# A change to a kernel

A Trainium2 kernel in Tile for eight cores. Each change is traced through the code before it is run; then its result is given, and at the end why.

## The kernel

This version passes the check below. Parts that the changes do not touch are left out, as marked.

~~~python
from concourse import mybir, bass
from concourse.libnrt import (
    TRN2_NUM_CORES_PER_NODE,
    PhysicalAddress,
    get_dma_mask_from_physical,
    logical_to_physical_core_id,
)
from concourse.masks import make_identity
DBG = False
F32 = mybir.dt.float32
BF = mybir.dt.bfloat16
ACT = mybir.ActivationFunctionType
ALU = mybir.AluOpType
AX = mybir.AxisListType
NODE = TRN2_NUM_CORES_PER_NODE
# ... lines 16 to 22 stand in the diff
        "L1_ffn_weight1": (("core_a", "core_b", "hbm"), None, None),
        "L1_ffn_weight2": (("core_a", "core_b", "hbm"), None, None),
    }
def _phys(node_id_4):
    return [logical_to_physical_core_id(lg, node_id_4, trn_type="TRN2") for lg in range(NODE)]
def _engines(ps, pd, taken, count):
    free = get_dma_mask_from_physical(ps, pd) & ~taken
    mine = [e for e in range(16) if free >> e & 1][:count]
    assert len(mine) == count, (ps, pd, taken)
    return sum(1 << e for e in mine)
def exchange(tc, sends, outs, n_wait, stream=None):
    nc = tc.nc
    arms_alike = _phys(0) == _phys(1)
    with tc.collective(replica_groups=GROUPS, shared_outs=outs, sems=2, stream=stream) as cc:
        passed = cc.remote_sem_update_broadcast(cc.sems[1]).ins
        for arm in tc.SwitchCoreId([mybir.EngineType.Pool], n=NODE if arms_alike else 4 * NODE):
            phys = _phys(arm.node_id_4 & 1)
            me = arm.logical % 8
            ps = phys[arm.logical]
            taken, trs = 0, []
            for peer, src, dst, count in sends(me):
                pd = phys[arm.logical - me + peer]
                pa = PhysicalAddress.from_phys(pd)
                eng = _engines(ps, pd, taken, count)
                taken |= eng
                trs.append(
                    bass.RemoteDMATransfer(
                        dma_engine_mask=eng,
                        srcs=[src],
                        dsts=[bass.Dst(dst, rid=pa.rid, pnc=pa.pnc, write_sem=cc.sems[0].sem)],
                        alu_op=bass.HOSTGEN_ALU_COPY,
                    )
                )
            if trs:
                cc.remote_dma_fused(trs)
            n = n_wait(me) if callable(n_wait) else n_wait
            if callable(n_wait) and n:
                cc.wait_inc(cc.sems[0], n, acquire=outs)
        if not callable(n_wait):
            cc.wait_inc(cc.sems[0], n_wait, acquire=outs)
        cc.wait_inc(cc.sems[1], passed.remote_sem_inc(), acquire=outs)
def kernel(tc, ins, outs):
    nc = tc.nc
    V, S, G, T = nc.vector, nc.scalar, nc.gpsimd, nc.tensor
    out = outs[0]
    pid = nc.partition_id()
    half = pid % 2
    dbg = {}
    def dump(name, ap):
        if not DBG:
            return
        d = nc.dram_tensor("dbg_" + name, list(ap.shape), ap.dtype)
        nc.sync.dma_start(out=d[tuple(slice(None) for _ in ap.shape)], in_=ap)
    from contextlib import ExitStack
    es = ExitStack()
    with es:
        cst = es.enter_context(tc.sbuf_pool(name="cst", bufs=1))
        wts = es.enter_context(tc.sbuf_pool(name="wts", bufs=1))
        identf = cst.tile([128, 128], F32, name="identf")
        make_identity(nc, identf[:])
        ident = cst.tile([128, 128], BF, name="ident")
        V.tensor_copy(ident[:], identf[:])
        jm = cst.tile([128, 128], BF, name="jm")
        V.memset(jm[:], 1.0 / 128)
        cen = cst.tile([128, 128], BF, name="cen")
        V.tensor_scalar(cen[:], identf[:], -1.0 / 128, None, ALU.add)
        jm2 = cst.tile([128, 128], BF, name="jm2")
        V.memset(jm2[:], 1.0 / 256)
        jn2 = cst.tile([128, 128], BF, name="jn2")
        V.memset(jn2[:], -1.0 / 256)
        cen2 = cst.tile([128, 128], BF, name="cen2")
# ... lines 94 to 123 stand in the diff
        gam = load("gam", [128, 1], ins["L0_ffn_gamma"].rearrange("(c o) -> c o", o=1))
        bet = load("bet", [128, 1], ins["L0_ffn_beta"].rearrange("(c o) -> c o", o=1))
# ... lines 126 to 149 stand in the diff
        alog_b = wts.tile([128, 4, 16], BF, name="alog_b")
        ds_b = wts.tile([128, 4], BF, name="ds_b")
        al = ins["L1_conv_A_logs"].rearrange("(k d) n -> k d n", k=4)
# ... lines 153 to 162 stand in the diff
        gw_n = load("gw_n", [64, 128], ins["L1_ffn_gate_w"][:, :])
        gb_b = load("gb_b", [64, 1], ins["L1_ffn_gate_b"].rearrange("(c o) -> c o", o=1))
# ... lines 165 to 175 stand in the diff
            t = wts.tile(shape, F32, name=name)
            V.tensor_copy(t[:], src)
            return t
        bout = tofp("bout", bout_b[:], [128, 1])
        gamf = tofp("gamf", gam[:], [128, 1])
        betf = tofp("betf", bet[:], [128, 1])
        cwf = tofp("cwf", cw_b[:], [128, 2, 9])
        cbf = tofp("cbf", cb_b[:], [128, 2])
        dtbf = tofp("dtbf", dtb_b[:], [128, 4])
# ... lines 185 to 187 left out
        Am = wts.tile([128, 4, 16], F32, name="Am")
        WT = wts.tile([128, 128], BF, name="WT")
        VT = wts.tile([128, 128], BF, name="VT")
        winT = wts.tile([128, 4, 128], BF, name="winT")
        wbcT = wts.tile([128, 2, 128], BF, name="wbcT")
        wrT = wts.tile([128, 2, 32], BF, name="wrT")
        wdtT = wts.tile([32, 4, 128], BF, name="wdtT")
        woT = wts.tile([128, 2, 128], BF, name="woT")
        gwT = wts.tile([128, 64], BF, name="gwT")
# ... lines 197 to 330 stand in the diff
                cc.wait_inc(recv, inc, acquire=[stats[:]])
            tot = p2.tile([128, 2], F32, name="tot")
            V.tensor_reduce(tot[:], stats[:].rearrange("p r f -> p f r"), AX.X, ALU.add)
            V.tensor_scalar(tot[:], tot[:], 0.125, None, ALU.mult)
            mm = p2.tile([128, 4], F32, name="mm")
            V.tensor_tensor(mm[:, 0:1], tot[:, 0:1], tot[:, 0:1], ALU.mult)
            V.tensor_tensor(mm[:, 1:2], tot[:, 1:2], mm[:, 0:1], ALU.subtract)
            V.tensor_scalar(mm[:, 1:2], mm[:, 1:2], 0.0, None, ALU.max)
            S.activation(mm[:, 1:2], mm[:, 1:2], ACT.Ln, bias=eps5[:])
            S.activation(mm[:, 1:2], mm[:, 1:2], ACT.Exp, scale=-0.5)
# ... lines 341 to 369 stand in the diff
            dts = [p3.tile([128, L], BF, name=f"dt{k}") for k in range(4)]
# ... lines 371 to 379 stand in the diff
                    pad = pa_.tile([128, 66, 66], BF, name="pad")
                    G.memset(pad[:], 0.0)
                    for t in range(9):
                        G.tensor_scalar(dgc[:, b, t, :], ident[:], cwf[:, b, t:t + 1], None, ALU.mult)
                    for c in range(8):
                        pi = ps.tile([128, 512], F32, name="pi", tag="b")
                        T.matmul(pi[:], winT[:, b, :], xn3[:, 512 * c:512 * c + 512], start=True, stop=True)
                        V.tensor_copy(pad[:, 1 + 8 * c:9 + 8 * c, 1:65], pi[:].rearrange("p (a b) -> p a b", a=8))
                    for c in range(8):
                        pi = ps.tile([128, 512], F32, name="pcv", tag="b")
                        for t in range(9):
                            dy, dx = t // 3, t % 3
                            T.matmul(pi[:], dgc[:, b, t, :], pad[:, 8 * c + dy:8 * c + dy + 8, dx:dx + 64], start=t == 0, stop=t == 8)
                        S.activation(xc[:, 512 * c:512 * c + 512], pi[:], ACT.Silu, bias=cbf[:, b:b + 1])
                BCs = pa_.tile([128, L], BF, name="BCs")
                dr = pa_.tile([32, L], BF, name="dr")
                BCt = BCs[:].rearrange("p (w h) -> p h w", h=64)
                for c in range(8):
                    sl = slice(512 * c, 512 * c + 512)
                    pi = ps.tile([128, 512], F32, name="pbc", tag="b")
                    T.matmul(pi[:], wbcT[:, 0, :], xc0[:, sl], start=True, stop=False)
                    T.matmul(pi[:], wbcT[:, 1, :], xc1[:, sl], start=False, stop=True)
                    piv = pi[:].rearrange("p (a b) -> p a b", a=8)
                    for k in range(4):
                        rs = slice(32 * k, 32 * k + 32)
                        if k % 2 == 0:
                            V.tensor_copy(BCs[rs, sl], pi[rs, :])
# ... lines 407 to 415 left out
                for k in range(4):
                    dv = dts[k][:].rearrange("p (w h) -> p h w", h=64)
                    for c in range(8):
                        sl = slice(512 * c, 512 * c + 512)
# ... lines 420 to 426 left out
            with tc.psum_pool(name="psY", bufs=1) as ps, tc.sbuf_pool(name="p3b", bufs=1) as pb:
                yp = [ps.tile([128, 512], F32, name=f"yp{c}") for c in range(8)]
                first = True
                for k in (0, 2, 1, 3):
                    for n in range(16):
# ... lines 432 to 435 left out
                        nc.sync.dma_start(out=Cb[:], in_=bcd[r + 16:r + 17, :].to_broadcast([128, L]))
                        carry = None
                        for hc in ((0, 1) if k < 2 else (1, 0)):
                            cs = slice(H * hc, H * hc + H)
                            a = pb.tile([128, H], F32, name="a", bufs=2)
                            S.activation(a[:], dts[k][:, cs], ACT.Exp, scale=Am[:, k, n:n + 1])
                            bt = pb.tile([128, H], BF, name="bt", bufs=2)
                            V.tensor_tensor(bt[:], dtu[k][:, cs], Bb[:, cs], ALU.mult)
                            hh = pb.tile([128, H], BF, name="hh", bufs=2)
                            hC = pb.tile([128, H], BF, name="hC", bufs=2)
                            if k < 2:
                                V.tensor_tensor_scan(hh[:], a[:], bt[:], 0.0 if carry is None else carry[:, H - 1:H], ALU.mult, ALU.add)
                            else:
                                V.tensor_tensor_scan(hh[:, ::-1], a[:, ::-1], bt[:, ::-1], 0.0 if carry is None else carry[:, 0:1], ALU.mult, ALU.add)
                            carry = hh
                            G.tensor_tensor(hC[:], hh[:], Cb[:, cs], ALU.mult)
                            hv = hC[:].rearrange("p (w h) -> p h w", h=64)
                            for c in range(8) if k % 2 else range(4 * hc, 4 * hc + 4):
                                if k % 2 == 0:
                                    T.matmul(yp[c][:], ident[:], hC[:, 512 * c - H * hc:512 * c - H * hc + 512], start=first, stop=False)
                                else:
                                    ov = yp[c][:].rearrange("p (h w) -> p h w", w=64)[:, :, 32 * hc:32 * hc + 32]
                                    T.matmul(ov, ident[:], hv[:, 8 * c:8 * c + 8, :], start=False, stop=False)
                        first = False
                for c in range(8):
                    T.matmul(yp[c][:], dgD[:], xc0[:, 512 * c:512 * c + 512], start=False, stop=True)
                    yflat = ysb[:].rearrange("p a b -> p (a b)")
                    S.activation(yflat[:, 512 * c:512 * c + 512], yp[c][:], ACT.Copy)
        dump("y", ysb[:])
# ... lines 465 to 471 stand in the diff
            tn4 = p4.tile([128, H], BF, name="tn4")
            lg = p4.tile([64, H], F32, name="lg")
            ostage = p4.tile([128, 16, 128], BF, name="ostage")
            with tc.psum_pool(name="ps4", bufs=8) as ps, tc.sbuf_pool(name="p4a", bufs=1) as pa_:
                sz = [pa_.tile([128, H], BF, name=f"sz{b}") for b in range(2)]
                for b in range(2):
                    for c in range(4):
                        sl = slice(512 * c, 512 * c + 512)
                        pz = ps.tile([128, 512], F32, name="pz", tag="b")
                        T.matmul(pz[:], winT[:, 2 + b, :], xn3own[:, sl], start=True, stop=True)
                        S.activation(sz[b][:, sl], pz[:], ACT.Silu)
                for c in range(4):
                    sl = slice(512 * c, 512 * c + 512)
                    pcs, sqs = [], []
                    for b in range(2):
                        pc = ps.tile([128, 512], F32, name="pc", tag="b")
                        T.matmul(pc[:], cen2[:], yf[:, b, sl], start=True, stop=False)
                        T.matmul(pc[:], jn2[:], yf[:, 1 - b, sl], start=False, stop=True)
                        sq = pa_.tile([128, 512], BF, name="sq4", bufs=4)
                        S.activation(sq[:], pc[:], ACT.Square)
                        pcs.append(pc)
                        sqs.append(sq)
                    pv = ps.tile([128, 512], F32, name="pv", tag="b")
                    T.matmul(pv[:], jm2[:], sqs[0][:], start=True, stop=False)
                    T.matmul(pv[:], jm2[:], sqs[1][:], start=False, stop=True)
                    lnv = pa_.tile([128, 512], F32, name="lnv", bufs=2)
                    S.activation(lnv[:], pv[:], ACT.Ln, bias=eps5[:])
                    S.activation(lnv[:], lnv[:], ACT.Exp, scale=-0.5)
# ... lines 500 to 508 left out
                for c in range(4):
                    sl = slice(512 * c, 512 * c + 512)
# ... lines 511 to 544 left out
            with tc.psum_pool(name="ps5", bufs=1) as ps, tc.sbuf_pool(name="p5a", bufs=1) as pa_:
                pp = ps.tile([128, 64], F32, name="pp")
                for j in range(16):
                    js = slice(128 * j, 128 * j + 128)
                    pt = ps.tile([128, 192], F32, name="pt", bufs=3)
# ... lines 550 to 558 left out
                with tc.collective(replica_groups=GROUPS, shared_outs=[pin[:]], sems=1) as cc:
                    (recv,) = cc.sems
                    inc = cc.remote_dma_broadcast_einops(pin[:], pooled[:].rearrange("p (s e) -> p s e", s=8), remote_sem=recv, rearrange="R p S e -> S p R e")
# ... lines 562 to 582 left out
                with tc.collective(replica_groups=GROUPS, shared_outs=[oR[:]], sems=1) as cc:
                    (recv,) = cc.sems
                    inc = cc.remote_dma_broadcast_einops(oR[:], oS[:], remote_sem=recv, rearrange="R p S e -> S p R e")
# ... lines 586 to 606 left out
            with tc.If(pid == 0):
                for r in range(8):
                    eng = nc.sync if r % 2 else nc.scalar
                    eng.dma_start(out=of[2048 * r:2048 * r + 2048, :].rearrange("(j p) c -> p j c", p=128), in_=oall[:, r, :, :])
~~~

## The check

Each version is built for the chip and then run in the instruction-level simulator with its race detector on. The run must end, and the outputs must be finite and agree with the reference within bounds. A version can fail by a data race, a semaphore race, a deadlock, NaN or inf, wrong values, a read of memory that it has not written, or a refusal by the build. The simulator fills memory that was never written with NaN and refuses most reads of bytes that still belong to an earlier tile. Tile gives a tile its slot at its first write; tiles of one tag take their slots in the order in which the code first writes them, while other ready work may be reordered; a deadlock over slots is found when the kernel is built.

## Change 1, to the kernel above

~~~diff
--- before.py
+++ after.py
@@ -16,7 +16,9 @@
 GROUPS = [list(range(8))]
 L = 4096
 H = 2048
-NJ = 10
+NJ = 8
+SCORE_MAX = 60.0
+GAIN_MAX = 1.1
 def input_shard_spec():
     return {
         "x": (("core_a", "core_b"), None, None, None),
@@ -94,30 +96,40 @@
         V.tensor_scalar(cen2[:], identf[:], -1.0 / 256, None, ALU.add)
         ones = cst.tile([128, 128], BF, name="ones")
         V.memset(ones[:], 1.0)
+        onef = cst.tile([128, 1], F32, name="onef")
+        V.memset(onef[:], 1.0)
         eps5 = cst.tile([128, 1], F32, name="eps5")
         V.memset(eps5[:], 1e-5)
         eps6 = cst.tile([128, 1], F32, name="eps6")
         V.memset(eps6[:], 1e-6)
         def load(name, shape, src, eng=None, dtype=BF):
             t = wts.tile(shape, dtype, name=name)
-            (eng or nc.gpsimd).dma_start(out=t[:], in_=src)
+            (eng or nc.sync).dma_start(out=t[:], in_=src)
             return t
-        xf = ins["x"].rearrange("b h w c -> (b h w) c")
         big = es.enter_context(tc.sbuf_pool(name="big", bufs=1))
-        x2 = big.tile([128, L], BF, name="x2")
+        yf2 = big.tile([128, 2, H], BF, name="yf2")
+        yf = yf2[:]
         x2own = big.tile([128, H], BF, name="x2own")
         xn3own = big.tile([128, H], BF, name="xn3own")
         ysb = big.tile([128, 2, H], BF, name="ysb")
-        yf = x2[:].rearrange("p (a b) -> p a b", a=2)
         es12 = es.enter_context(ExitStack())
         bx1 = es12.enter_context(tc.sbuf_pool(name="bx1", bufs=1))
         x1 = bx1.tile([128, 2, H], BF, name="x1")
-        es1 = es12.enter_context(ExitStack())
-        bxa = es1.enter_context(tc.sbuf_pool(name="bxa", bufs=1))
-        xT = bxa.tile([128, 2, H], BF, name="xT")
-        x1own = bxa.tile([128, H], BF, name="x1own")
+        x1own = bx1.tile([128, H], BF, name="x1own")
+        xT = bx1.tile([128, H], BF, name="xT")
+        xtok = bx1.tile([128, 32, 128], BF, name="xtok")
+        xf = ins["x"].rearrange("b h w c -> (b h w) c")
+        for g in range(4):
+            eng = nc.scalar if g % 2 else nc.sync
+            base = half * H if g < 2 else H - half * H
+            eng.dma_start(out=xtok[:, 8 * g:8 * g + 8, :], in_=xf[bass.ds(base + 1024 * (g % 2), 1024), :].rearrange("(j p) c -> p j c", p=128))
+        hm2 = cst.tile([128, 2], F32, name="hm2")
+        V.memset(hm2[:, 0:1], -30000.0)
+        V.memset(hm2[:, 1:2], 0.0)
+        hmask = cst.tile([128, 1], F32, name="hmask")
         wqkv = load("wqkv", [128, 384], ins["L0_conv_w_qkv"][:, :], nc.sync)
-        wout = load("wout", [128, 128], ins["L0_conv_w_out"][:, :], nc.sync)
+        nc.sync.dma_start(out=hmask[:], in_=hm2[:, bass.ds(half, 1)])
+        wout = load("wout", [128, 128], ins["L0_conv_w_out"][:, :])
         bout_b = load("bout_b", [128, 1], ins["L0_conv_b_out"].rearrange("(c o) -> c o", o=1))
         Wn = load("Wn", [128, 128], ins["L0_ffn_W"][:, :])
         Vn = load("Vn", [128, 128], ins["L0_ffn_V"][:, :])
@@ -126,24 +138,24 @@
         dOwn = bass.ds(half * 128, 128)
         dOth = bass.ds(128 - half * 128, 128)
         win_n = wts.tile([128, 4, 128], BF, name="win_n")
-        G.dma_start(out=win_n[:, 0, :], in_=ins["L1_conv_in_proj_w"][dOwn, :])
-        G.dma_start(out=win_n[:, 1, :], in_=ins["L1_conv_in_proj_w"][dOth, :])
-        G.dma_start(out=win_n[:, 2:4, :], in_=ins["L1_conv_in_proj_w"][256:512, :].rearrange("(b p) c -> p b c", p=128))
+        nc.sync.dma_start(out=win_n[:, 0, :], in_=ins["L1_conv_in_proj_w"][dOwn, :])
+        nc.sync.dma_start(out=win_n[:, 1, :], in_=ins["L1_conv_in_proj_w"][dOth, :])
+        nc.sync.dma_start(out=win_n[:, 2:4, :], in_=ins["L1_conv_in_proj_w"][256:512, :].rearrange("(b p) c -> p b c", p=128))
         cw_f = ins["L1_conv_conv_w"].rearrange("d o a b -> d (o a b)")
         cw_b = wts.tile([128, 2, 9], BF, name="cw_b")
-        G.dma_start(out=cw_b[:, 0, :], in_=cw_f[dOwn, :])
-        G.dma_start(out=cw_b[:, 1, :], in_=cw_f[dOth, :])
+        nc.sync.dma_start(out=cw_b[:, 0, :], in_=cw_f[dOwn, :])
+        nc.sync.dma_start(out=cw_b[:, 1, :], in_=cw_f[dOth, :])
         cb_s = ins["L1_conv_conv_b"].rearrange("(c o) -> c o", o=1)
         cb_b = wts.tile([128, 2], BF, name="cb_b")
-        G.dma_start(out=cb_b[:, 0:1], in_=cb_s[dOwn, :])
-        G.dma_start(out=cb_b[:, 1:2], in_=cb_s[dOth, :])
+        nc.sync.dma_start(out=cb_b[:, 0:1], in_=cb_s[dOwn, :])
+        nc.sync.dma_start(out=cb_b[:, 1:2], in_=cb_s[dOth, :])
         xp = ins["L1_conv_x_proj_w"]
         wbc_n = wts.tile([128, 2, 128], BF, name="wbc_n")
         wr_n = wts.tile([32, 2, 128], BF, name="wr_n")
         for k in range(4):
             for i, dd in enumerate((dOwn, dOth)):
-                G.dma_start(out=wbc_n[32 * k:32 * k + 32, i, :], in_=xp[k, 8:40, dd])
-                G.dma_start(out=wr_n[8 * k:8 * k + 8, i, :], in_=xp[k, 0:8, dd])
+                nc.sync.dma_start(out=wbc_n[32 * k:32 * k + 32, i, :], in_=xp[k, 8:40, dd])
+                nc.sync.dma_start(out=wr_n[8 * k:8 * k + 8, i, :], in_=xp[k, 0:8, dd])
         wdt_n = wts.tile([128, 4, 4, 8], BF, name="wdt_n")
         V.memset(wdt_n[:], 0.0)
         dtb_b = wts.tile([128, 4], BF, name="dtb_b")
@@ -153,10 +165,10 @@
         dsr = ins["L1_conv_Ds"].rearrange("(k d o) -> k d o", k=4, o=1)
         dtbr = ins["L1_conv_dt_proj_b"].rearrange("k (d o) -> k d o", o=1)
         for k in range(4):
-            G.dma_start(out=wdt_n[:, k, k, :], in_=ins["L1_conv_dt_proj_w"][k, dOwn, :])
-            G.dma_start(out=dtb_b[:, k:k + 1], in_=dtbr[k, dOwn, :])
-            G.dma_start(out=alog_b[:, k, :], in_=al[k, dOwn, :])
-            G.dma_start(out=ds_b[:, k:k + 1], in_=dsr[k, dOwn, :])
+            nc.sync.dma_start(out=wdt_n[:, k, k, :], in_=ins["L1_conv_dt_proj_w"][k, dOwn, :])
+            nc.sync.dma_start(out=dtb_b[:, k:k + 1], in_=dtbr[k, dOwn, :])
+            nc.sync.dma_start(out=alog_b[:, k, :], in_=al[k, dOwn, :])
+            nc.sync.dma_start(out=ds_b[:, k:k + 1], in_=dsr[k, dOwn, :])
         ng_b = load("ng_b", [128, 2], ins["L1_conv_norm_g"].rearrange("(b p) -> p b", p=128))
         nb_b = load("nb_b", [128, 2], ins["L1_conv_norm_b"].rearrange("(b p) -> p b", p=128))
         wo_n = load("wo_n", [128, 256], ins["L1_conv_out_proj_w"][:, :])
@@ -165,11 +177,11 @@
         w1 = load("w1", [128, 8, 512], ins["L1_ffn_weight1"][:, 0:128, :].rearrange("e d h -> d e h"))
         w1b_n = wts.tile([32, 128], BF, name="w1b_n")
         for e in range(8):
-            G.dma_start(out=w1b_n[4 * e:4 * e + 4, :], in_=ins["L1_ffn_weight1"][e, 128, :].rearrange("(c p) -> c p", p=128))
+            nc.sync.dma_start(out=w1b_n[4 * e:4 * e + 4, :], in_=ins["L1_ffn_weight1"][e, 128, :].rearrange("(c p) -> c p", p=128))
         w1b = wts.tile([128, 32], F32, name="w1b")
         w2 = wts.tile([128, 8, 4, 128], BF, name="w2")
         for e in range(8):
-            G.dma_start(out=w2[:, e], in_=ins["L1_ffn_weight2"][e, 0:512, :].rearrange("(c p) o -> p c o", p=128))
+            nc.sync.dma_start(out=w2[:, e], in_=ins["L1_ffn_weight2"][e, 0:512, :].rearrange("(c p) o -> p c o", p=128))
         w2b_n = load("w2b_n", [8, 128], ins["L1_ffn_weight2"][:, 512, :])
         w2b = wts.tile([128, 8], F32, name="w2b")
         def tofp(name, src, shape):
@@ -197,134 +209,232 @@
         sD = wts.tile([128, 1], F32, name="sD")
         dgD = wts.tile([128, 128], BF, name="dgD")
         def ln_cm(pool, ps, src, dst, n, eps):
-            for c in range(n // 512):
-                sl = slice(c * 512, c * 512 + 512)
+            for c0 in range(0, n, 512):
+                w = min(512, n - c0)
+                sl = slice(c0, c0 + w)
                 pc = ps.tile([128, 512], F32, name="pc", tag="b")
-                T.matmul(pc[:], cen[:], src[:, sl], start=True, stop=True)
+                T.matmul(pc[:, :w], cen[:], src[:, sl], start=True, stop=True)
                 sq = pool.tile([128, 512], BF, name="sq", bufs=2)
-                S.activation(sq[:], pc[:], ACT.Square)
+                S.activation(sq[:, :w], pc[:, :w], ACT.Square)
                 pv = ps.tile([128, 512], F32, name="pv", tag="b")
-                T.matmul(pv[:], jm[:], sq[:], start=True, stop=True)
+                T.matmul(pv[:, :w], jm[:], sq[:, :w], start=True, stop=True)
                 lnv = pool.tile([128, 512], F32, name="lnv", bufs=2)
-                S.activation(lnv[:], pv[:], ACT.Ln, bias=eps[:])
-                S.activation(lnv[:], lnv[:], ACT.Exp, scale=-0.5)
-                V.tensor_tensor(dst[:, sl], pc[:], lnv[:], ALU.mult)
+                S.activation(lnv[:, :w], pv[:, :w], ACT.Ln, bias=eps[:])
+                S.activation(lnv[:, :w], lnv[:, :w], ACT.Exp, scale=-0.5)
+                V.tensor_tensor(dst[:, sl], pc[:, :w], lnv[:, :w], ALU.mult)
         with ExitStack() as st:
             p1 = st.enter_context(tc.sbuf_pool(name="p1", bufs=1))
-            QT = p1.tile([128, L], BF, name="QT")
+            QT = p1.tile([128, H], BF, name="QT")
             KT = p1.tile([128, L], BF, name="KT")
             Vt = p1.tile([128, 32, 128], BF, name="Vt")
-            Mneg = p1.tile([128, H], BF, name="Mneg")
-            G.memset(Mneg[:], 0.0)
-            with tc.psum_pool(name="ps1", bufs=8) as ps, tc.sbuf_pool(name="p1a", bufs=1) as pa_:
-                xtok = pa_.tile([128, 32, 128], BF, name="xtok")
-                nc.sync.dma_start(out=xtok[:, 0:16, :], in_=xf[bass.ds(half * H, H), :].rearrange("(j p) c -> p j c", p=128))
-                nc.scalar.dma_start(out=xtok[:, 16:32, :], in_=xf[bass.ds(H - half * H, H), :].rearrange("(j p) c -> p j c", p=128))
-                xTf = xT[:].rearrange("p a b -> p (a b)")
-                xn = pa_.tile([128, L], BF, name="xn")
-                for g in range(8):
-                    pt = ps.tile([128, 512], F32, name="pt", tag="b")
-                    for j in range(4):
-                        T.matmul(pt[:, 128 * j:128 * j + 128], xtok[:, 4 * g + j, :], ident[:], start=True, stop=True)
-                    V.tensor_copy(xTf[:, 512 * g:512 * g + 512], pt[:])
-                ln_cm(pa_, ps, xTf, xn, L, eps6)
-                qs = pa_.tile([128, 2, 8], F32, name="qs")
-                for i, dst in ((0, QT), (1, KT)):
-                    for c in range(8):
-                        pq = ps.tile([128, 512], F32, name="pq", tag="b")
-                        T.matmul(pq[:], wqkv[:, 128 * i:128 * i + 128], xn[:, 512 * c:512 * c + 512], start=True, stop=True)
-                        V.tensor_copy(dst[:, 512 * c:512 * c + 512], pq[:])
-                        junk = pa_.tile([128, 512], BF, name="junk", bufs=2)
-                        S.activation(junk[:], pq[:], ACT.Square, accum_out=qs[:, i, c:c + 1])
-                for c in range(8):
-                    pv = ps.tile([128, 4, 128], F32, name="pvv", tag="b")
-                    for j in range(4):
-                        jj = 4 * c + j
-                        T.matmul(pv[:, j, :], xn[:, 128 * jj:128 * jj + 128], wqkv[:, 256:384], start=True, stop=True)
-                    V.tensor_copy(Vt[:, 4 * c:4 * c + 4, :], pv[:])
-                qn = pa_.tile([128, 2], F32, name="qn")
-                V.tensor_reduce(qn[:], qs[:], AX.X, ALU.add)
-                S.activation(qn[:], qn[:], ACT.Sqrt)
-                V.tensor_scalar(qn[:], qn[:], 1e-12, None, ALU.max)
-                qr = pa_.tile([128, 2], F32, name="qr")
-                V.reciprocal(qr[:], qn[:])
-                ksc = pa_.tile([128, 1], F32, name="ksc")
-                V.tensor_tensor(ksc[:], qr[:, 0:1], qr[:, 1:2], ALU.mult)
-                V.tensor_scalar(ksc[:], ksc[:], 10.0, None, ALU.mult)
-                V.tensor_scalar(KT[:], KT[:], ksc[:], None, ALU.mult)
-                def tr(dst, src, np_, nf):
-                    pt = ps.tile([128, 512], F32, name="ptw", tag="b")
-                    T.matmul(pt[:nf, :np_], src, ident[:np_, :np_], start=True, stop=True)
-                    V.tensor_copy(dst, pt[:nf, :np_])
-                tr(WT[:], Wn[:], 128, 128)
-                tr(VT[:], Vn[:], 128, 128)
-                for b in range(4):
-                    tr(winT[:, b, :], win_n[:, b, :], 128, 128)
-                for b in range(2):
-                    tr(wbcT[:, b, :], wbc_n[:, b, :], 128, 128)
-                    tr(wrT[:, b, :], wr_n[:, b, :], 32, 128)
-                    tr(woT[:, b, :], wo_n[:, 128 * b:128 * b + 128], 128, 128)
-                for k in range(4):
-                    tr(wdtT[:, k, :], wdt_n[:, k, :, :].rearrange("p a b -> p (a b)"), 128, 32)
-                tr(gwT[:], gw_n[:], 64, 128)
-                tr(w1b[:], w1b_n[:], 32, 128)
-                tr(w2b[:], w2b_n[:], 8, 128)
+            xnt = p1.tile([128, 32, 128], BF, name="xnt")
+            xn = p1.tile([128, L], BF, name="xn")
+            ps = st.enter_context(tc.psum_pool(name="psA", bufs=1))
+            pb = st.enter_context(tc.sbuf_pool(name="p1b", bufs=1))
+            def slot():
+                return ps.tile([128, 2, 512], F32, name="sp", bufs=3)
+            mv = p1.tile([128, 32, 2], F32, name="mv")
+            nr = p1.tile([128, 32, 2], F32, name="nr")
+            gram = ps.tile([128, 512], F32, name="av")
+            for g in range(4):
+                gs = slice(8 * g, 8 * g + 8)
+                for j in range(8 * g, 8 * g + 8):
+                    bs6 = p1.tile([128, 6], F32, name="bs6", bufs=8)
+                    V.bn_stats(bs6[:], xtok[:, j, :])
+                    V.bn_aggr(mv[:, j, :], bs6[:])
+                S.activation(nr[:, gs, 0], mv[:, gs, 1], ACT.Ln, bias=eps6[:])
+                S.activation(nr[:, gs, 0], nr[:, gs, 0], ACT.Exp, scale=-0.5)
+                V.scalar_tensor_tensor(nr[:, gs, 1], mv[:, gs, 0], -1.0, nr[:, gs, 0], ALU.mult, ALU.mult)
+                pt = slot()
+                for j in range(8 * g, 8 * g + 8):
+                    if j % 2:
+                        S.activation(xnt[:, j, :], xtok[:, j, :], ACT.Identity, bias=nr[:, j, 1:2], scale=nr[:, j, 0:1])
+                    else:
+                        V.tensor_scalar(xnt[:, j, :], xtok[:, j, :], nr[:, j, 0:1], nr[:, j, 1:2], ALU.mult, ALU.add)
+                    T.matmul(gram[:, 0:128], xnt[:, j, :], xnt[:, j, :], start=j == 0, stop=j == 31)
+                    jj = j % 8
+                    T.matmul(pt[:, jj // 4, 128 * (jj % 4):128 * (jj % 4) + 128], xnt[:, j, :], ident[:], start=True, stop=True)
+                for i in range(2):
+                    (S.activation if i else V.tensor_copy)(xn[:, 1024 * g + 512 * i:1024 * g + 512 * i + 512], pt[:, i, :], *([ACT.Copy] if i else []))
+            gs_ = p1.tile([128, 128], BF, name="gs_")
+            V.tensor_copy(gs_[:], gram[:, 0:128])
+            gw = ps.tile([128, 512], F32, name="den")
+            T.matmul(gw[:, 0:256], gs_[:], wqkv[:, 0:256], start=True, stop=True)
+            gp = p1.tile([128, 256], BF, name="gp")
+            V.tensor_tensor(gp[:], gw[:, 0:256], wqkv[:, 0:256], ALU.mult)
+            T.matmul(gw[:, 256:257], gp[:, 0:128], ones[:, 0:1], start=True, stop=True)
+            T.matmul(gw[:, 257:258], gp[:, 128:256], ones[:, 0:1], start=True, stop=True)
+            qn = p1.tile([128, 2], F32, name="qn")
+            V.tensor_scalar(qn[:], gw[:, 256:258], 1e-24, None, ALU.max)
+            S.activation(qn[:], qn[:], ACT.Ln)
+            S.activation(qn[:], qn[:], ACT.Exp, scale=-0.5)
+            ksc = p1.tile([128, 1], F32, name="ksc")
+            V.tensor_scalar(ksc[:], qn[:, 0:1], qn[:, 1:2], 10.0, ALU.mult, ALU.mult)
+            def make_q(c):
+                sl = slice(512 * c, 512 * c + 512)
+                pq = slot()
+                T.matmul(pq[:, 0, :], wqkv[:, 0:128], xn[:, sl], start=True, stop=True)
+                V.tensor_scalar(QT[:, sl], pq[:, 0, :], ksc[:], None, ALU.mult)
+            def make_kv(c):
+                sl = slice(512 * c, 512 * c + 512)
+                pk = slot()
+                T.matmul(pk[:, 0, :], wqkv[:, 128:256], xn[:, sl], start=True, stop=True)
+                for j in range(4):
+                    T.matmul(pk[:, 1, 128 * j:128 * j + 128], xn[:, 512 * c + 128 * j:512 * c + 128 * j + 128], wqkv[:, 256:384], start=True, stop=True)
+                V.tensor_copy(KT[:, sl], pk[:, 0, :])
+                V.tensor_copy(Vt[:, 4 * c:4 * c + 4, :], pk[:, 1, :].rearrange("p (a b) -> p a b", a=4))
+            make_q(0)
+            make_kv(0)
+            make_kv(1)
+            def make_xT(i):
+                pt = slot()
+                for j in range(8):
+                    T.matmul(pt[:, j // 4, 128 * (j % 4):128 * (j % 4) + 128], xtok[:, 8 * i + j, :], ident[:], start=True, stop=True)
+                V.tensor_copy(xT[:, 1024 * i:1024 * i + 1024], pt[:].rearrange("p a b -> p (a b)"))
+            def trs(lst):
+                pt = slot()
+                for i, (dst, src, np_, nf) in enumerate(lst):
+                    T.matmul(pt[:nf, i // 4, 128 * (i % 4):128 * (i % 4) + np_], src, ident[:np_, :np_], start=True, stop=True)
+                for i, (dst, src, np_, nf) in enumerate(lst):
+                    V.tensor_copy(dst, pt[:nf, i // 4, 128 * (i % 4):128 * (i % 4) + np_])
+            extra = {}
+            for c in range(2, 8):
+                extra[(0, 4 * (c - 2) + 1)] = lambda c=c: make_kv(c)
+            for c in range(1, 4):
+                extra[(0, 24 + 2 * c)] = lambda c=c: make_q(c)
+            for i in range(2):
+                extra[(0, 25 + 2 * i)] = lambda i=i: make_xT(i)
+            extra[(1, 10)] = lambda: trs([(WT[:], Wn[:], 128, 128), (VT[:], Vn[:], 128, 128)] + [(winT[:, b, :], win_n[:, b, :], 128, 128) for b in range(4)] + [(gwT[:], gw_n[:], 64, 128)])
+            extra[(1, 14)] = lambda: trs([(wbcT[:, b, :], wbc_n[:, b, :], 128, 128) for b in range(2)] + [(woT[:, b, :], wo_n[:, 128 * b:128 * b + 128], 128, 128) for b in range(2)] + [(wrT[:, b, :], wr_n[:, b, :], 32, 128) for b in range(2)] + [(w1b[:], w1b_n[:], 32, 128), (w2b[:], w2b_n[:], 8, 128)])
+            extra[(1, 18)] = lambda: trs([(wdtT[:, k, :], wdt_n[:, k, :, :].rearrange("p a b -> p (a b)"), 128, 32) for k in range(4)])
+            def rest():
                 S.activation(Am[:], alog_b[:], ACT.Exp)
                 V.tensor_scalar(Am[:], Am[:], -1.0, None, ALU.mult)
                 V.tensor_reduce(sD[:], ds_b[:], AX.X, ALU.add)
                 V.tensor_scalar(dgD[:], ident[:], sD[:], None, ALU.mult)
-            with tc.psum_pool(name="psA", bufs=1) as ps, tc.sbuf_pool(name="p1b", bufs=1) as pb:
-                for qc in range(4):
-                    qsl = slice(512 * qc, 512 * qc + 512)
-                    av = ps.tile([128, 512], F32, name="av")
-                    den = ps.tile([128, 512], F32, name="den")
-                    for kc in range(32):
-                        ksl = slice(128 * kc, 128 * kc + 128)
-                        for hp in range(2):
-                            sp = ps.tile([128, 2, 512], F32, name="sp", bufs=3)
+            extra[(1, 20)] = rest
+            flags = p1.tile([128, 2], F32, name="flags")
+            flagi = wts.tile([1, 2], mybir.dt.int32, name="flagi")
+            def guard():
+                mx = p1.tile([128, 2], F32, name="mx")
+                V.tensor_reduce(mx[:, 0:1], QT[:], AX.X, ALU.max, apply_absolute_value=True)
+                V.tensor_reduce(mx[:, 1:2], KT[:], AX.X, ALU.max, apply_absolute_value=True)
+                bd = p1.tile([128, 2], F32, name="bd")
+                V.tensor_tensor(bd[:, 0:1], mx[:, 0:1], mx[:, 1:2], ALU.mult)
+                pt = slot()
+                T.matmul(pt[:, 0, 0:128], Vn[:], Vn[:], start=True, stop=True)
+                V.tensor_reduce(bd[:, 1:2], pt[:, 0, 0:128], AX.X, ALU.add, apply_absolute_value=True)
+                bh = p1.tile([128, 2, 128], F32, name="bh")
+                V.tensor_scalar(bh[:, 0, :], identf[:], bd[:, 0:1], None, ALU.mult)
+                V.tensor_scalar(bh[:, 1, :], identf[:], bd[:, 1:2], None, ALU.mult)
+                T.matmul(pt[0:1, 1, 0:256], onef[:, 0:1], bh[:].rearrange("p a b -> p (a b)"), start=True, stop=True)
+                hsum = p1.tile([1, 8], F32, name="hsum")
+                V.tensor_reduce(hsum[:, 0:4], pt[0:1, 1, 0:128].rearrange("p (h d) -> p h d", h=4), AX.X, ALU.add)
+                V.tensor_reduce(hsum[:, 4:5], hsum[:, 0:4], AX.X, ALU.max)
+                V.tensor_reduce(hsum[:, 5:6], pt[0:1, 1, 128:256], AX.X, ALU.max)
+                V.tensor_scalar(hsum[:, 6:7], hsum[:, 4:5], SCORE_MAX, None, ALU.is_gt)
+                V.tensor_scalar(hsum[:, 7:8], hsum[:, 5:6], GAIN_MAX, None, ALU.is_gt)
+                V.tensor_copy(flagi[:], hsum[:, 6:8])
+            extra[(2, 4)] = guard
+            def attend(qsl, qt, score_bias, x):
+                av = ps.tile([128, 512], F32, name="av")
+                den = ps.tile([128, 512], F32, name="den")
+                pend = []
+                def flush():
+                    kc, hp, pp = pend.pop(0)
+                    for j in range(2):
+                        h = 2 * hp + j
+                        hs = slice(32 * h, 32 * h + 32)
+                        h2 = (h + 2) % 4
+                        T.matmul(av[hs, :], Vt[:, kc, hs], pp[:, j, :], start=kc == 0, stop=kc == 31, tile_position=(0, 32 * h))
+                        T.matmul(den[32 * h2:32 * h2 + 32, :], ones[:, 0:32], pp[:, j, :], start=kc == 0, stop=kc == 31, tile_position=(0, 32 * h2))
+                for kc in range(32):
+                    ksl = slice(128 * kc, 128 * kc + 128)
+                    x(kc)
+                    for hp in range(2):
+                        sp = slot()
+                        for j in range(2):
+                            h = 2 * hp + j
+                            hs = slice(32 * h, 32 * h + 32)
+                            T.matmul(sp[:, j, :], KT[hs, ksl], qt[hs, :], start=True, stop=score_bias is None)
+                            if score_bias is not None:
+                                T.matmul(sp[:, j, :], ones[hs, :], score_bias[hs, :], start=False, stop=True)
+                        if len(pend) == 2:
+                            flush()
+                        pp = pb.tile([128, 2, 512], BF, name="pp", bufs=4)
+                        S.activation(pp[:], sp[:], ACT.Exp)
+                        pend.append((kc, hp, pp))
+                while pend:
+                    flush()
+                rd = pb.tile([128, 512], F32, name="rd", bufs=2)
+                V.reciprocal(rd[0:64, :], den[64:128, :])
+                V.reciprocal(rd[64:128, :], den[0:64, :])
+                o = pb.tile([128, 512], BF, name="o", bufs=2)
+                V.tensor_tensor(o[:], av[:], rd[:], ALU.mult)
+                sp = slot()
+                T.matmul(sp[:, 0, :], wout[:], o[:], start=True, stop=True)
+                V.scalar_tensor_tensor(x1own[:, qsl], sp[:, 0, :], bout[:], xT[:, qsl], ALU.add, ALU.add)
+            for qc in range(4):
+                attend(slice(512 * qc, 512 * qc + 512), QT[:, 512 * qc:512 * qc + 512], None, lambda kc: extra.get((qc, kc), lambda: None)())
+            bad_score = nc.values_load(flagi[0:1, 0:1], min_val=0, max_val=1)
+            with tc.If(bad_score == 1):
+                Mneg = pb.tile([128, H], BF, name="Mneg")
+                nmx = pb.tile([128, 128], BF, name="nmx")
+                V.memset(nmx[:], 0.0)
+                with tc.For_i(0, H, 128) as q0:
+                    qb1 = pb.tile([128, 128], BF, name="qb1")
+                    V.tensor_copy(qb1[:], QT[:, bass.ds(q0, 128)])
+                    hm = pb.tile([128, 4, 8], F32, name="hm")
+                    for h in range(4):
+                        hs = slice(32 * h, 32 * h + 32)
+                        for c in range(4):
+                            sp = slot()
                             for j in range(2):
-                                h = 2 * hp + j
-                                hs = slice(32 * h, 32 * h + 32)
-                                T.matmul(sp[:, j, :], KT[hs, ksl], QT[hs, qsl], start=True, stop=False)
-                                T.matmul(sp[:, j, :], ones[hs, :], Mneg[hs, qsl], start=False, stop=True)
-                            pp = pb.tile([128, 2, 512], BF, name="pp", bufs=4)
-                            S.activation(pp[:], sp[:], ACT.Exp)
-                            for j in range(2):
-                                h = 2 * hp + j
-                                hs = slice(32 * h, 32 * h + 32)
-                                T.matmul(av[hs, :], Vt[:, kc, hs], pp[:, j, :], start=kc == 0, stop=kc == 31, tile_position=(0, 32 * h))
-                                T.matmul(den[hs, :], ones[:, 0:32], pp[:, j, :], start=kc == 0, stop=kc == 31, tile_position=(0, 32 * h))
-                    rd = pb.tile([128, 512], F32, name="rd", bufs=2)
-                    V.reciprocal(rd[:], den[:])
-                    o = pb.tile([128, 512], BF, name="o", bufs=2)
-                    V.tensor_tensor(o[:], av[:], rd[:], ALU.mult)
-                    sp = ps.tile([128, 2, 512], F32, name="sp", bufs=3)
-                    T.matmul(sp[:, 0, :], wout[:], o[:], start=True, stop=True)
-                    V.scalar_tensor_tensor(x1own[:, qsl], sp[:, 0, :], bout[:], xT[:, 0, qsl], ALU.add, ALU.add)
+                                T.matmul(sp[:, j, :], qb1[hs, :], KT[hs, 1024 * c + 512 * j:1024 * c + 512 * j + 512], start=True, stop=True)
+                            V.tensor_reduce(hm[:, h, 2 * c:2 * c + 2], sp[:], AX.X, ALU.max)
+                    hx = pb.tile([128, 4], F32, name="hx")
+                    V.tensor_reduce(hx[:], hm[:], AX.X, ALU.max)
+                    V.tensor_scalar(nmx[:].rearrange("p (h d) -> p h d", d=32)[:, :, 0], hx[:], -1.0, None, ALU.mult)
+                    sp = slot()
+                    T.matmul(sp[:, 0, 0:128], nmx[:], ident[:], start=True, stop=True)
+                    V.tensor_copy(Mneg[:, bass.ds(q0, 128)], sp[:, 0, 0:128])
+                with tc.For_i(0, H, 512) as q0:
+                    qb5 = pb.tile([128, 512], BF, name="qb5")
+                    V.tensor_copy(qb5[:], QT[:, bass.ds(q0, 512)])
+                    mb5 = pb.tile([128, 512], BF, name="mb5")
+                    V.tensor_copy(mb5[:], Mneg[:, bass.ds(q0, 512)])
+                    attend(bass.ds(q0, 512), qb5[:], mb5[:], lambda kc: None)
         def pair_ag(me):
             b, h = me - me % 2, me % 2
             return [(b + p, x1own[:], x1[:, h, :], 8) for p in range(2)]
         exchange(tc, pair_ag, [x1[:]], 16)
-        es1.close()
         x1f = x1[:].rearrange("p a b -> p (a b)")
         dump("x1", x1f)
+        NC = NJ + H
         with tc.sbuf_pool(name="p2", bufs=1) as p2:
-            wx = p2.tile([128, L], BF, name="wx")
             stat = p2.tile([128, 2], F32, name="stat")
             stats = p2.tile([128, 8, 2], F32, name="stats")
+            wx = p2.tile([128, NC], BF, name="wx")
+            wxn = p2.tile([128, NC], BF, name="wxn")
+            hal = p2.tile([128, NJ], BF, name="hal")
             with tc.psum_pool(name="ps2", bufs=8) as ps, tc.sbuf_pool(name="p2a", bufs=1) as pa_:
-                tn = pa_.tile([128, L], BF, name="tn")
-                ln_cm(pa_, ps, x1f, tn, L, eps5)
-                bst = pa_.tile([128, 8, 6], F32, name="bst")
-                for c in range(8):
+                tn = pa_.tile([128, H], BF, name="tn")
+                ln_cm(pa_, ps, x1own, tn, H, eps5)
+                bst = pa_.tile([128, 4, 6], F32, name="bst")
+                for c in range(4):
                     pw = ps.tile([128, 512], F32, name="pw", tag="b")
                     T.matmul(pw[:], WT[:], tn[:, 512 * c:512 * c + 512], start=True, stop=True)
                     V.bn_stats(bst[:, c, :], pw[:])
-                    S.activation(wx[:, 512 * c:512 * c + 512], pw[:], ACT.Copy)
+                    S.activation(wx[:, NJ + 512 * c:NJ + 512 * c + 512], pw[:], ACT.Copy)
                 V.bn_aggr(stat[:], bst[:].rearrange("p a b -> p (a b)"))
                 m2 = pa_.tile([128, 1], F32, name="m2")
                 V.tensor_tensor(m2[:], stat[:, 0:1], stat[:, 0:1], ALU.mult)
                 V.tensor_tensor(stat[:, 1:2], stat[:, 1:2], m2[:], ALU.add)
+                th = pa_.tile([128, NJ], BF, name="th")
+                ln_cm(pa_, ps, x1[:, 0, H - NJ:H], th, NJ, eps5)
+                pw = ps.tile([128, 512], F32, name="pw", tag="b")
+                T.matmul(pw[:, 0:NJ], WT[:], th[:], start=True, stop=True)
+                S.activation(wx[:, 0:NJ], pw[:, 0:NJ], ACT.Copy)
             with tc.collective(replica_groups=GROUPS, shared_outs=[stats[:]], sems=1) as cc:
                 (recv,) = cc.sems
                 inc = cc.remote_dma_broadcast_einops(stats[:], stat[:], remote_sem=recv, repeat="R p f -> S p R f")
@@ -341,29 +451,48 @@
             V.tensor_tensor(mm[:, 2:3], mm[:, 1:2], gamf[:], ALU.mult)
             V.tensor_tensor(mm[:, 3:4], mm[:, 2:3], tot[:, 0:1], ALU.mult)
             V.tensor_tensor(mm[:, 3:4], betf[:], mm[:, 3:4], ALU.subtract)
-            wxn = p2.tile([128, L], BF, name="wxn")
             V.tensor_scalar(wxn[:], wx[:], mm[:, 2:3], mm[:, 3:4], ALU.mult, ALU.add)
-            ya = p2.tile([128, L + 2], BF, name="ya")
-            yb = p2.tile([128, L + 2], BF, name="yb")
+            V.tensor_scalar(wxn[:, 0:NJ], wxn[:, 0:NJ], hmask[:], None, ALU.add)
+            ya = p2.tile([128, NC + 2], BF, name="ya")
+            yb = p2.tile([128, NC + 2], BF, name="yb")
             G.memset(ya[:], 0.5)
-            G.memset(ya[:, 0:1], 0.0)
-            G.memset(yb[:, 0:1], 0.0)
-            with tc.psum_pool(name="psR", bufs=4) as ps:
+            G.memset(yb[:, 0:1], 0.5)
+            yown = ya if NJ % 2 == 0 else yb
+            with tc.psum_pool(name="psR", bufs=8) as ps:
+                cuts = [(0, NJ + 512)] + [(NJ + 512 * c, NJ + 512 * c + 512) for c in range(1, 4)]
                 for it in range(NJ):
                     src, dst = (ya, yb) if it % 2 == 0 else (yb, ya)
-                    for c in range(4):
-                        pr = ps.tile([128, 1024], F32, name="pr")
-                        for j in range(2):
-                            o0 = 1024 * c + 512 * j
-                            T.matmul(pr[:, 512 * j:512 * j + 512], ident[:], wxn[:, o0:o0 + 512], start=True, stop=False)
-                        for j in range(2):
-                            o0 = 1024 * c + 512 * j
-                            T.matmul(pr[:, 512 * j:512 * j + 512], VT[:], src[:, o0:o0 + 512], start=False, stop=True)
-                        S.activation(dst[:, 1 + 1024 * c:1 + 1024 * c + 1024], pr[:], ACT.Sigmoid)
-            V.tensor_tensor(x2[:], x1f, (ya if NJ % 2 == 0 else yb)[:, 1:L + 1], ALU.add)
+                    for lo, hi in [(0, NJ)] + [(NJ + 512 * c, NJ + 512 * c + 512) for c in range(4)]:
+                        pr = ps.tile([128, 512], F32, name="pr")
+                        T.matmul(pr[:, 0:hi - lo], VT[:], src[:, lo:hi], start=True, stop=False)
+                        T.matmul(pr[:, 0:hi - lo], ident[:], wxn[:, lo:hi], start=False, stop=True)
+                        S.activation(dst[:, 1 + lo:1 + hi], pr[:, 0:hi - lo], ACT.Sigmoid)
+            bad_gain = nc.values_load(flagi[0:1, 1:2], min_val=0, max_val=1)
+            with tc.If(bad_gain == 1):
+                with tc.psum_pool(name="psF", bufs=4) as ps, tc.sbuf_pool(name="pF", bufs=1) as pf_:
+                    tn = pf_.tile([128, L], BF, name="tn")
+                    ln_cm(pf_, ps, x1f, tn, L, eps5)
+                    wxf = pf_.tile([128, L], F32, name="wxf")
+                    for c in range(8):
+                        pw = ps.tile([128, 512], F32, name="pw", tag="b")
+                        T.matmul(pw[:], WT[:], tn[:, 512 * c:512 * c + 512], start=True, stop=True)
+                        V.tensor_scalar(wxf[:, 512 * c:512 * c + 512], pw[:], mm[:, 2:3], mm[:, 3:4], ALU.mult, ALU.add)
+                    yfull = pf_.tile([128, L], BF, name="yfull")
+                    ycol = pf_.tile([128, 1], BF, name="ycol")
+                    V.memset(ycol[:], 0.0)
+                    with tc.For_i(0, L, 32) as t0:
+                        wc = pf_.tile([128, 32], F32, name="wc")
+                        V.tensor_copy(wc[:], wxf[:, bass.ds(t0, 32)])
+                        yc = pf_.tile([128, 32], BF, name="yc")
+                        for j in range(32):
+                            pr = ps.tile([128, 512], F32, name="pr", tag="b")
+                            T.matmul(pr[:, 0:1], VT[:], ycol[:] if j == 0 else yc[:, j - 1:j], start=True, stop=True)
+                            S.activation(yc[:, j:j + 1], pr[:, 0:1], ACT.Sigmoid, bias=wc[:, j:j + 1])
+                        V.tensor_copy(ycol[:], yc[:, 31:32])
+                        V.tensor_copy(yfull[:, bass.ds(t0, 32)], yc[:])
+                    V.tensor_copy(yown[:, 1 + NJ:1 + NC], yfull[:, bass.ds(half * H, H)])
+            V.tensor_tensor(x2own[:], x1own[:], yown[:, 1 + NJ:1 + NC], ALU.add)
         es12.close()
-        dump("x2", x2[:])
-        nc.sync.dma_start(out=x2own[:], in_=x2[:, bass.ds(half * H, H)])
         bcd = nc.dram_tensor("bcd", [128, L], BF)
         with ExitStack() as st:
             p3 = st.enter_context(tc.sbuf_pool(name="p3", bufs=1))
@@ -371,9 +500,14 @@
             dtu = [p3.tile([128, L], BF, name=f"dtu{k}") for k in range(4)]
             xc0 = p3.tile([128, L], BF, name="xc0")
             with tc.psum_pool(name="ps3", bufs=8) as ps, tc.sbuf_pool(name="p3a", bufs=1) as pa_:
-                xn3 = pa_.tile([128, L], BF, name="xn3")
-                ln_cm(pa_, ps, x2, xn3, L, eps6)
-                nc.sync.dma_start(out=xn3own[:], in_=xn3[:, bass.ds(half * H, H)])
+                xn3t = pa_.tile([128, 2, H], BF, name="xn3t")
+                ln_cm(pa_, ps, x2own, xn3own, H, eps6)
+                def pair_xn(me):
+                    b, h = me - me % 2, me % 2
+                    return [(b + p, xn3own[:], xn3t[:, h, :], 8) for p in range(2)]
+                exchange(tc, pair_xn, [xn3t[:]], 16)
+                xn3 = xn3t[:].rearrange("p a b -> p (a b)")
+                dump("xn3", xn3)
                 xc1 = pa_.tile([128, L], BF, name="xc1")
                 dgc = pa_.tile([128, 2, 9, 128], BF, name="dgc")
                 for b, xc in ((0, xc0), (1, xc1)):
@@ -465,7 +599,7 @@
         def pair_a2a(me):
             b, h = me - me % 2, me % 2
             return [(b + p, ysb[:, p, :], yf[:, h, :], 8) for p in range(2)]
-        exchange(tc, pair_a2a, [x2[:]], 16)
+        exchange(tc, pair_a2a, [yf], 16)
         with ExitStack() as st:
             p4 = st.enter_context(tc.sbuf_pool(name="p4", bufs=1))
             x3 = p4.tile([128, H], BF, name="x3")
~~~

### Trace

1. Hunks in diff order.
- NJ drops to 8; SCORE_MAX and GAIN_MAX are new.
- cst gains `onef`, `hm2`, `hmask`; the weight loads move from gpsimd to sync; `yf2` replaces the alias of `x2`; bx1 now holds `x1`, `x1own`, `xT` (own half only) and `xtok`.
- `ln_cm` takes widths under 512.
- Attention is rewritten: LN in token layout, norms from a Gram matrix, `extra` jobs inside `attend`, flags, an If fallback. PSUM tags are sp (3 slots of 2 banks), av, den.
- p2 works on the own half plus an 8-token halo, with an If fallback.
- `pair_xn` exchanges `xn3own` into `xn3t`.
- `pair_a2a` names `[yf]`.

2. Loads. May sync carry them? The Trainium skill's DMA page ties a casting DMA to GpSimd. `xf`, `wqkv` and `wout` already went to BF tiles by sync, so those inputs are bf16. The other dtypes are not printed, and nothing points at a cast. `xtok` for g=0..3 starts at half*H, half*H+1024, H-half*H, and that plus 1024: own half first, as before. `wdt_n` is memset before its DMAs, and Tile tracks that.

3. PSUM budget. sp 3×2, av 1, den 1 make 8 banks. `gram` carries name av and `gw` name den. `gram` is last read by the copy to `gs_`, and `gw` by `qn`; both come before the first flush. `attend` first writes av, then den; both are released by `rd` and `o`, which need no later slot. With sp, each slot is written by T and freed by one S or V read; `pend` holds only pp tiles, at most 2 before a flush, plus the new one, against 4. No slot cycle forms.

4. LN and transposes. `bn_aggr` gives mean and variance; `nr` holds rstd and -mean*rstd, so `xnt` = x*rstd - mean*rstd on either engine. In g=0, j=0..3 fill bank 0 of `pt` and 4..7 bank 1, each column block start and stop. A start clears bits, not data, and nothing there accumulates. `gram` accumulates j=0..31 alone in its bank.

5. Norms. G·W is multiplied elementwise by W, then summed over partitions by `ones[:, 0:1]`: the sum of q² per channel. Columns 256 and 257 each start afresh; the second start clears only bits. Clamp 1e-24 on the square equals 1e-12 on the norm. `ksc` now scales Q instead of K; the per-channel product is unchanged.

6. Are K, V and Q ready when used? kv(2) is at kc=1 and needed at kc=8; kv(7) at kc=21 and needed at 28; kv(0) and kv(1) are made before. q(1..3) come at 26, 28, 30, the xT jobs at 25 and 27, before qc 0 ends. The keys are distinct. `guard` at (2,4) sees complete QT and KT. In program order each writer precedes its reader, so Tile adds the wait.

7. `trs`. The lists have 7, 8 and 4 entries, so i//4 is at most 1. `gwT`: K=64, output [128,64]; `wdtT`: 32 output partitions of 128 columns. Do different row tiles share a bank at once? In the second list bank 1 has K=32, 32, 32, 8, all at row 0; in the first, K=64 follows K=128, whose rows overlap. No pair sits in disjoint row tiles.

8. Score matmuls: `KT[hs, ksl]` uses row tiles 2hp and 2hp+1, which write banks j=0 and j=1, so within one `sp` tile different row tiles do not meet in one bank. Flush: h=0 writes av[0:32] and den[64:96]; h=3 writes av[96:128] and den[32:64]. Each start clears its own bank × quadrant. `rd[0:64]` from den[64:128] gives rows 0-31 head 0 and 32-63 head 1; the other half mirrors it. One input only, so the two-input quadrant hazard does not arise.

9. `guard`. `bd` is put on a diagonal and summed by an fp32 matmul with `onef`, output [1,256]. Heads are summed by 32, then maxed; `flagi` gets both comparisons before either `values_load`. With normalized Q and K the score bound would be small: channel entries near 1/64, hence near 2 in total against 60. In the score fallback `nmx` puts -max in row 32h after the transpose, and `ones[hs]` adds it back over 32 rows. `Mneg` is filled by 16 trips before the 4 trips of `attend`. How the builder treats loops inside an If cannot be seen further; no operand there is plainly illegal.

10. p2. Own-half statistics from 8 cores, times 0.125, cover every token once. The halo is `x1[:, 0, H - NJ:H]`, written by `pair_ag`, whose wait acquires `x1`. `wx` 0:8 and 8:2056 are both written before `wxn`.

11. Recurrence. For half 0, `hmask` is -30000, so the sigmoid is 0 and y at index 8 becomes the zero initial state. For half 1 the mask is 0. it=0 reads `ya`, all 0.5, and writes `yb[1:2057]`; it=1 reads `yb[0:2056]`, whose column 0 is memset. The cuts 0-8 and four of 512 end at 2056. it=7 writes `ya`, and `yown` is `ya`. Does 8 suffice? GAIN_MAX bounds the squared norm of V by 1.1, so with sigmoid slope 1/4 the error shrinks by about 0.26 a trip: about 2e-5, below bf16. Above the bound the sequential fallback recomputes 4096 tokens from `ycol`=0 and copies the half at half*H.

12. psR holds 8 banks and closes before psF opens 4; ps2 is closed before psR. `x2own` comes from `x1own` and `yown`, replacing the DMA out of `x2`.

13. `pair_xn`. Could a peer write `xn3t` while its bytes still belong to p2 or bx1? It is in `shared_outs`, the form that `stats` in the recycled pool p2 uses with its collective's ready signals. Two senders of 8 engines each would give 16, the value waited for, as for `x1`. The wait acquires `xn3t` before `xn3` is read; the halves land in global order. `xn3own` is not rewritten later in the printed lines.

14. `yf`. `yf2` is [128,2,H], same indices as the old alias; its 8 KiB replaces `x2`'s, and the permanent pools otherwise grow by a few tiny tiles. In p1 the big tiles are 24 (big), 24 (bx1), 36 (p1) and about 20 KiB (p1b) plus weights, far under 208 KiB.

15. Weighing. No fault is found. The riskiest new access is the remote write into `xn3t` in recycled memory, closed by `exchange(tc, pair_xn, [xn3t[:]], 16)`. Remaining doubt is on the builder's handling of the If and loop fallbacks and on unprinted dtypes. The forecast is a pass.

Verdict before the run: it passes the check (chance of passing: 73 in 100).

### Result

The version passed the check.

## Why change 1 passed

A near version read memory that it had not written, or went out of bounds:

~~~text
concourse.bass_interp.WorkerFailure: Worker process crashed during simulation: 1 (exit code 1), 2 (exit code 1), 3 (exit code 1), 4 (exit code 1), 5 (exit code 1), 6 (exit code 1), 7 (exit code 1), 8 (exit code 1)
Worker 1 raised RuntimeError: Attempt to read data for sbuf tensor xT_144 (id: 23) accessed memory that's uninitialized
(The other workers' errors are in this exception's `raised`, and on stderr.)
~~~

From that version to this one:

~~~diff
--- before.py
+++ after.py
@@ -304,5 +304,5 @@
                 extra[(0, 24 + 2 * c)] = lambda c=c: make_q(c)
             for i in range(2):
-                extra[(1, 2 + 4 * i)] = lambda i=i: make_xT(i)
+                extra[(0, 25 + 2 * i)] = lambda i=i: make_xT(i)
             extra[(1, 10)] = lambda: trs([(WT[:], Wn[:], 128, 128), (VT[:], Vn[:], 128, 128)] + [(winT[:, b, :], win_n[:, b, :], 128, 128) for b in range(4)] + [(gwT[:], gw_n[:], 64, 128)])
             extra[(1, 14)] = lambda: trs([(wbcT[:, b, :], wbc_n[:, b, :], 128, 128) for b in range(2)] + [(woT[:, b, :], wo_n[:, 128 * b:128 * b + 128], 128, 128) for b in range(2)] + [(wrT[:, b, :], wr_n[:, b, :], 32, 128) for b in range(2)] + [(w1b[:], w1b_n[:], 32, 128), (w2b[:], w2b_n[:], 8, 128)])
~~~

It holds because every part of `xT` is written, in program order, before the residual add reads it. The rule comes from the check: the simulator refuses most reads of memory that was never written. Tile orders a read after a write that precedes it in the code, so an earlier-placed read has nothing to wait for.

`attend` ends each query block with `V.scalar_tensor_tensor(x1own[:, qsl], sp[:, 0, :], bout[:], xT[:, qsl], ALU.add, ALU.add)`. For qc=0 that reads columns 0 to 511, after kc=31.

Here `extra[(0, 25 + 2 * i)]` runs `make_xT(0)` at kc=25 and `make_xT(1)` at kc=27 of block 0. They write columns 0 to 1023 and 1024 to 2047, so all four blocks find their bytes.

The near version used `extra[(1, 2 + 4 * i)]`, in block 1 at kc=2 and kc=6. Block 0's add then came before any writer, which fits the message naming `xT_144` as uninitialized. The message does not name the reading instruction; that add is the only printed read of `xT`. Keys 25 and 27 also displace no other job: block 0 holds 1, 5, 9, 13, 17, 21 for K/V and 26, 28, 30 for Q.

On a chip. No chip run of this version is shown, and a pass in the simulator leaves that open.

The trace in hindsight. The forecast was right. Step 6 decided it: "the xT jobs at 25 and 27, before qc 0 ends". Step 15 ranked `xn3t` above it.

Step 3, "freed by one S or V read": the LN loop's `pt` has one V and one S read, and `trs` has up to eight. Its "plus the new one" is false too: `flush` comes first, so `pend` holds at most 2.

Step 9, "near 1/64, hence near 2": those entries give 10·32/4096, about 0.08; the maxima used by `guard` are larger, unstated.

Step 11, "about 2e-5" is the contraction 0.26 to the eighth, not the error, which is up to about 1.3e-4 in norm; still below bf16.

Step 2 rested on unprinted dtypes. The pass settles that the build accepts the fallbacks, not that they ran.

To carry over. When setup work is moved into jobs keyed by loop position, compare each job's key with the first iteration that reads its result, including the reads at the end of a block.
